# A change to a kernel

A Trainium2 kernel in raw Bass. Each change is traced through the code before it is run; then its result is given, and at the end why.

## The inputs

The reference program's inputs, by name, type and shape:

~~~text
x: float32 [50000, 128]
src: int32 [25000]
dst: int32 [25000]
edge_attr_128: float32 [25000, 128]
edge_type_8: int32 [25000]
edge_weight: float32 [25000]
L0_gnn_w1a: float32 [128, 64]
L0_gnn_b1a: float32 [64]
L0_gnn_w1b: float32 [64, 64]
L0_gnn_b1b: float32 [64]
L0_gnn_w2a: float32 [64, 256]
L0_gnn_b2a: float32 [256]
L0_gnn_w2b: float32 [256, 256]
L0_gnn_b2b: float32 [256]
L0_gnn_wl: float32 [256, 128]
L0_gnn_bl: float32 [128]
L1_gnn_bases: float32 [4, 128, 128]
L1_gnn_w_comp: float32 [8, 4]
L2_gnn_W: float32 [128, 128]
L2_gnn_bias: float32 [128]
L3_gnn_W: float32 [3, 128, 128]
L3_gnn_att_src: float32 [3, 128]
L3_gnn_att_dst: float32 [3, 128]
L3_gnn_W_e: float32 [3, 128, 128]
L3_gnn_att_edge: float32 [3, 128]
L3_gnn_bias: float32 [3, 128]
L3_gnn_ln_gamma: float32 [3, 128]
L3_gnn_ln_beta: float32 [3, 128]
~~~

## The kernel

This version passes the check below. Parts that the changes do not touch are left out, as marked.

~~~python
from contextlib import ExitStack
import numpy as np
import concourse.bass as bass
from concourse import mybir
F32 = mybir.dt.float32
I32 = mybir.dt.int32
BF16 = mybir.dt.bfloat16
ALU = mybir.AluOpType
ACT = mybir.ActivationFunctionType
AXX = mybir.AxisListType.X
N = 50000
E = 25000
D = 128
H = 64
CE = 127
G4 = 4
ROWP = 100
CHUNKS = 2 * ROWP
AG = CHUNKS // G4
SLOTS = 128 * CHUNKS
GN = 128 * G4
DG = -(-N // GN)
NPAD = DG * GN
# ... lines 24 to 30 stand in the diff
    full = (count - 1) // UN
    for i in range(UN * first):
        step(i // UN, i % UN)
    with eng.Fori(first, full) as k:
        for u in range(UN):
            step(k, u)
    for i in range(full * UN, count + lag):
        step(i // UN, i % UN)
def live(k, u, lag, count):
    return not isinstance(k, int) or 0 <= UN * k + u - lag < count
def wait(eng, sem, value):
    if not isinstance(value, int) or value > 0:
        eng.wait_ge(sem, value)
class Chain:
    def __init__(self, eng, sem, per):
        self.eng, self.sem, self.per, self.j = eng, sem, per, per
# ... lines 47 to 53 left out
    def last(self, hold=None):
        if hold:
            hold(self.eng, (self.sem, self.n * self.per + self.j))
# ... lines 57 to 61 left out
class Net:
# ... lines 63 to 65 left out
    def scope(self, phase):
        ctx = ExitStack()
        nc = self.nc
        def sb(name, shape, dt=F32):
            return ctx.enter_context(nc.sbuf_tensor(f"{phase}_{name}", shape, dt))
# ... lines 71 to 73 left out
        def sem(name):
            sems.append(nc.alloc_semaphore(name=f"{phase}_{name}"))
            return sems[-1]
# ... lines 77 to 84 left out
        def sb(n, shape, dt=F32):
            return mem.enter_context(nc.sbuf_tensor(f"{name}_{n}", shape, dt))
# ... lines 87 to 89 left out
    def allocate(self, ctx):
        nc = self.nc
        self.begun = ctx.enter_context(nc.semaphore("begun"))
        def sb(name, shape, dt=F32):
            return ctx.enter_context(nc.sbuf_tensor(name, shape, dt))
        def dram(name, rows, width, dt=F32):
            return nc.dram_tensor(name, (rows, width), dt, kind="Internal").ap()
        self.ident = sb("ident", [128, 128])
        self.iota = sb("iota", [128, 128])
        self.msgs = sb("msgs", [128, CHUNKS, XW])
        self.slot_id = sb("slot_id", [128, CHUNKS], I32)
        self.q = sb("q", [128, CHUNKS])
        self.src_i = sb("src_i", [128, CHUNKS], I32)
        self.dst_i = sb("dst_i", [128, CHUNKS], I32)
        self.own_i = sb("own_i", [128, CHUNKS], I32)
# ... lines 105 to 110 stand in the diff
        self.dis = sb("dis", [128, CHUNKS])
        self.att_s = sb("att_s", [128, CHUNKS, 3])
        self.w_edge = sb("w_edge", [128, CHUNKS])
        self.w_self = sb("w_self", [128, CHUNKS])
# ... lines 115 to 137 left out
        self.t2 = dram("t_h1", SLOTS + NPAD, H)
        self.t3 = dram("t_x1", SLOTS + NPAD, D)
        self.t4 = dram("t_x2", SLOTS + 128, D)
        self.th = [dram(f"t_gat{l}", SLOTS + NPAD, XW) for l in range(3)]
        self.x3 = dram("t_x3", SLOTS + NPAD, D)
# ... lines 143 to 149 stand in the diff
        for sem, value in waits:
            wait(eng, sem, value)
    def slots(self, t, k, u, lag=0):
        v = t[0:SLOTS, :].rearrange("(p c) f -> p c f", p=128)
        return v[:, bass.ds((UN * k + u - lag) * G4, G4), :]
    def nodes(self, t, k, u, lag=0, base=SLOTS):
        v = t[base:base + NPAD, :].rearrange("(g p j) f -> g p j f", p=128, j=G4)
        return v[bass.ds(UN * k + u - lag, 1), :, :, :].rearrange("g p j f -> p (g j) f")
    def weights_parts(self, sb, ps, sem):
# ... lines 159 to 166 left out
        loaded, ready, folded, turned, kept, made = (
            sem("w_loaded"), sem("ready"), sem("folded"), sem("w_turned"), sem("kept"), sem("made"))
        zeroed, stored, centred, columns = sem("zeroed"), sem("stored"), sem("centred"), sem("columns")
# ... lines 170 to 197 left out
        def store(sp):
            sp.wait_ge(zeroed, 1)
            sp.dma_start(self.t4[SLOTS:SLOTS + 128, :], spread[:, 3, :]).then_inc(stored, 16)
            sp.wait_ge(loaded, 16 * len(loads))
            sp.wait_ge(stored, 16)
        def fill(pool):
# ... lines 204 to 206 left out
            nc.gpsimd.memset(spread[:, 3, :], 0.0).then_inc(zeroed, 1)
            nc.gpsimd.memset(begin[:], 0.0).then_inc(self.begun, 1)
            pool.wait_ge(ready, 3)
            nc.gpsimd.affine_select(out=self.ident[:], in_=self.ident[:], compare_op=ALU.not_equal,
                                    fill=1.0, base=0, pattern=[[-1, 128]],
                                    channel_multiplier=1).then_inc(ready, 1)
# ... lines 213 to 269 left out
        def turn(pe):
# ... lines 271 to 276 left out
            nc.tensor.transpose(p_x[:, 3 * D:4 * D], wgr[:], self.ident[:]).then_inc(turned, 1)
# ... lines 278 to 294 left out
    def segments_parts(self, sb, ps, sem):
        nc, a = self.nc, self.a
        whole = E // RE
# ... lines 298 to 305 left out
        deg_tmp = sb("nodes", [128, NPAD // 128], I32)
# ... lines 307 to 309 left out
        loaded, cleared, told, v, turned, rows_done, gone = (
            sem("loaded"), sem("cleared"), sem("told"), sem("v"), sem("turned"), sem("rows_done"), sem("gone"))
# ... lines 312 to 324 left out
        def load(sp):
            sp.wait_ge(cleared, 4)
            for dst, src in dst_loads + other_loads:
                sp.dma_start(dst, src).then_inc(loaded, 16)
# ... lines 329 to 342 stand in the diff
            nc.gpsimd.memset(raw[:].rearrange("p a b -> p (a b)"), 0).then_inc(cleared, 1)
            nc.gpsimd.memset(wr[:], 0.0).then_inc(cleared, 1)
            nc.gpsimd.memset(row[:].rearrange("p a b -> p (a b)"), 0.0).then_inc(cleared, 1)
        def tell(pool):
            nc.gpsimd.iota(halves(pos[:]), pattern=[[0, 2], [1, 128]], base=0, channel_multiplier=0,
                           allow_small_or_imprecise_dtypes=True).then_inc(told, 1)
            nc.gpsimd.iota(deg_tmp[:], pattern=[[1, NPAD // 128]], base=SLOTS,
                           channel_multiplier=NPAD // 128).then_inc(told, 1)
# ... lines 351 to 356 stand in the diff
        def find(dve):
            count = [0]
            def after(ins):
                count[0] += 1
# ... lines 361 to 367 stand in the diff
            at = lambda t: halves(t[:])[:, :, 1:128]
            nc.vector.tensor_tensor(at(start), cur, halves(dstf[:, 0:RE]), ALU.not_equal).then_inc(v, 1)
            nc.vector.tensor_tensor(at(self.end), cur, halves(dstf[:, 2:RE + 2]), ALU.not_equal).then_inc(v, 1)
            nc.vector.tensor_copy(halves(row[:, 0])[:, :, 1:128], halves(raw[:, 0])).then_inc(v, 1)
            nc.vector.tensor_scalar(halves(row[:, 1])[:, :, 1:128], cur, float(N - 1), None, ALU.min).then_inc(v, 1)
            nc.vector.tensor_copy(halves(row[:, 3])[:, :, 1:128], halves(wr[:])).then_inc(v, 1)
            nc.vector.tensor_copy(halves(row[:, 4])[:, :, 1:128], halves(raw[:, 1])).then_inc(v, 1)
            count[0] += 6
            dve.wait_ge(v, count[0])
            nc.vector.tensor_scalar(self.notend[:], self.end[:], -1.0, 1.0, ALU.mult, ALU.add).then_inc(v, 1)
            nc.vector.tensor_scalar(self.startneg[:], start[:], -BIG, None, ALU.mult).then_inc(v, 1)
            nc.vector.tensor_scalar(halves(row[:, 2])[:, :, 1:128], cur, float(-FAR), None, ALU.add).then_inc(v, 1)
            nc.vector.tensor_tensor(tmp[:], self.end[:], pos[:], ALU.mult).then_inc(v, 1)
            count[0] += 4
            dve.wait_ge(v, count[0])
# ... lines 383 to 403 left out
            dve.wait_ge(turned, 1)
            both = lambda t: t.rearrange("q (p j) -> q j p", j=2)
            of = lambda n: p[n][:, 0:CHUNKS].rearrange("q (j p) -> q j p", j=2)
            nc.vector.tensor_copy(both(self.src_i[:]), of(0)).then_inc(v, 1)
            nc.vector.tensor_copy(both(self.dst_i[:]), of(1)).then_inc(v, 1)
            nc.vector.tensor_copy(both(self.own_i[:]), of(2)).then_inc(v, 1)
            nc.vector.tensor_copy(both(wcol[:]), of(3)).then_inc(v, 1)
            nc.vector.tensor_copy(both(ty[:]), of(4)).then_inc(v, 1)
            nc.vector.tensor_copy(both(self.q[:]), of(5)).then_inc(v, 1)
            nc.vector.tensor_copy(self.flag_rows[:].rearrange("o a b -> o (a b)"), p[6][0:1, 0:2 * ROWP]).then_inc(v, 1)
# ... lines 414 to 420 stand in the diff
            for n in range(6):
                for j in range(2):
                    nc.tensor.transpose(p[n][:, j * ROWP:(j + 1) * ROWP], row[:, n, j * 128:(j + 1) * 128], idp)
            nc.tensor.transpose(p[6][0:1, 0:ROWP], self.preneg[:, 255:256], idp)
            nc.tensor.transpose(p[6][0:1, ROWP:2 * ROWP], self.open[:, 0:1], idp).then_inc(turned, 1)
# ... lines 426 to 428 left out
        ctx, sb, ps, sem = self.scope("st")
# ... lines 430 to 456 left out
    def gather_group(self, pool, k, u, count, idx, stage, staged, table, ring, width, arrived, freed, **bound):
        nc = self.nc
        def put(k, u):
            if not isinstance(k, int) or k > 0:
                pool.wait_ge(arrived[u], 16 * G4 * k)
            i = UN * k + u
            nc.gpsimd.tensor_copy(stage[:, u, :], idx[:, bass.ds(i * G4, G4)]).then_inc(staged, 1)
# ... lines 464 to 468 left out
        self.hold(pool, (staged, i + 1), *freed(k, u))
        for j in range(G4):
            nc.gpsimd.indirect_dma_start(
                out=ring[:, u, j, 0:width], out_offset=None, in_=table,
                in_offset=bass.IndirectOffsetOnAxis(ap=stage[:, u, j:j + 1], axis=0), **bound).then_inc(arrived[u], 16)
    def resident_gather(self, idx, table, width, arrived, chunks=range(CHUNKS), **bound):
        for c in chunks:
# ... lines 476 to 520 stand in the diff
        if part == 0:
            for j in range(G4):
                last = nc.vector.bn_stats(out=st[:, j, :], in_=rows(j))
            chain.put(last)
        elif part == 1:
            chain.last(self.hold)
# ... lines 527 to 538 left out
    def norm_apply(self, out, rows, rs, nb, tiles=range(G4)):
        for j in tiles:
            last = self.nc.scalar.activation(out[:, j, :], rows[:, j, :], ACT.Identity,
                                             bias=nb[:, j:j + 1], scale=rs[:, j:j + 1])
# ... lines 543 to 549 stand in the diff
            x = sb("x", [128, UN, G4, D])
            xt = sb("xt", [D, GN]); ha = sb("ha", [D, GN // 2]); ht = sb("ht", [D, GN // 2]); hh = sb("hh", [D, 2, 2, GN])
            h1 = sb("h1", [128, 2, G4, H])
            r = sb("r", [128, 2, G4, D]); x1 = sb("x1", [128, 2, G4, D]); v = sb("v", [128, 2, G4, D])
            x3 = sb("x3", [128, 2, G4, D]); x3t = sb("x3t", [D, GN]); h0 = sb("h0", [128, 2, G4, XW])
# ... lines 555 to 561 left out
            arrived = [sem(f"arrived{u}") for u in range(UN)]
            out2, out3, outx, outh = ([sem(f"{n}{u}") for u in range(2)] for n in ("out2_", "out3_", "outx_", "outh_"))
            names = ("pe_xt", "act_xt", "pe_a", "act_a", "pe_b", "act_b", "pe_h1", "dve_h1", "pe_c", "act_c",
                     "pe_o", "dve_r", "dve_inv", "act_rs", "dve_nb", "act_x1", "dve_v", "dve_inv2", "act_rs2",
# ... lines 566 to 571 stand in the diff
                def step(k, u):
                    i = UN * k + u
                    if live(k, u, 0, DG):
                        wait(sp, s["dve_r"], i - UN + 1)
                        if isinstance(i, int) and i == DG - 1:
                            sp.dma_start(x[0:last_rows, u], a["x"][(DG - 1) * GN:N, :].rearrange("(p j) f -> p j f", j=G4)).then_inc(arrived[u], 16)
                        else:
                            t = a["x"][0:(DG - 1) * GN, :].rearrange("(g p j) f -> g p j f", p=128, j=G4)
                            sp.dma_start(x[:, u], t[bass.ds(i, 1)].rearrange("g p j f -> p (g j) f")).then_inc(arrived[u], 16)
                    for lag, done, table, rows, sems in ((2, "dve_h1", self.t2, h1, out2), (5, "act_x1", self.t3, x1, out3),
                                                         (7, "act_x3", self.x3, x3, outx), (9, "dve_h0", self.th[0], h0, outh)):
                        if live(k, u, lag, DG):
                            w = (u - lag) % 2
                            sp.wait_ge(s[done], i - lag + 1)
                            sp.dma_start(self.nodes(table, k, u, lag), rows[:, w]).then_inc(sems[w], 16)
                steps(sp, DG, 9, step, 3)
                for o in (out2, out3, outx, outh):
                    self.all_stored(sp, o, DG)
# ... lines 590 to 597 stand in the diff
                    i = UN * k + u
                    def folded(tiles):
                        if live(k, u, 2, DG):
                            if tiles[0] == 0:
                                pe.wait_ge(s["act_c"], i - 1)
                                wait(pe, s["dve_r"], i - 2)
# ... lines 604 to 617 left out
                    if live(k, u, 1, DG):
                        self.hold(pe, (s["act_a"], i), (s["dve_h1"], i - 1))
                        nc.tensor.matmul(p_b[:, 0:256], self.w1b2[:], ha[:], start=True, stop=True).then_inc(s["pe_b"], 1)
                    if live(k, u, 0, DG):
                        pe.wait_ge(arrived[u], 16 * (k + 1))
# ... lines 623 to 633 left out
                    if live(k, u, 0, DG):
                        pe.wait_ge(s["act_xt"], i + 1)
                        wait(pe, s["act_a"], i)
                        for b in range(2):
                            m = nc.tensor.matmul(p_a[b * H:(b + 1) * H, 0:256], self.w1a[:], xt[:, b * 256:(b + 1) * 256], start=True, stop=True)
                        m.then_inc(s["pe_a"], 1)
# ... lines 640 to 652 left out
            def _(act):
                def step(k, u):
# ... lines 655 to 663 left out
                    if live(k, u, 1, DG):
                        act.wait_ge(s["pe_b"], i)
                        wait(act, s["pe_c"], i - 1)
                        wait(act, s["pe_h1"], i - 1)
                        nc.scalar.activation(ht[:], p_b[:, 0:256], ACT.Relu, bias=self.b1b2[:]).then_inc(s["act_b"], 1)
                    if live(k, u, 0, DG):
                        act.wait_ge(s["pe_xt"], i + 1)
                        wait(act, s["pe_a"], i)
# ... lines 672 to 704 left out
            def _(dve):
                link1 = Chain(dve, s["link1"], 7)
                link2 = Chain(dve, s["link2"], 3)
                def step(k, u):
# ... lines 709 to 735 left out
                    if live(k, u, 3, DG):
# ... lines 737 to 739 left out
                        nc.vector.tensor_tensor(r[:, w3 % 2].rearrange("p a b -> p (a b)"), p_o[:],
                                                x[:, w3].rearrange("p a b -> p (a b)"), ALU.add).then_inc(s["dve_r"], 1)
                    rows_out(0)
                    if live(k, u, 3, DG):
                        dve.wait_ge(s["dve_r"], i - 2)
# ... lines 745 to 776 left out
    def select_group(self, m, k, u, lag, weight=None, tiles=range(G4)):
# ... lines 778 to 795 left out
    def ring_gather(self, nc, pool, sb, sem, idx, table, width, ring, arrived, freeing, per, count=AG, **bound):
# ... lines 797 to 803 left out
    def stored(self, eng, sems, k, u, lag):
        n = UN * k + u - lag
        if len(sems) == UN:
            if not isinstance(n, int):
                eng.wait_ge(sems[(u - lag) % UN], 16 * (k + (u - lag) // UN))
            elif n >= UN:
                eng.wait_ge(sems[n % UN], 16 * (n // UN))
        elif not isinstance(n, int):
            eng.wait_ge(sems[(u - lag) % 2], 16 * (2 * k + (u - lag) // 2))
        elif n >= 2:
            eng.wait_ge(sems[n % 2], 16 * (n // 2))
    def stored_rows(self, eng, sem, times):
        wait(eng, sem, 16 * G4 * times)
    def all_stored(self, eng, sems, count):
        for w, sem in enumerate(sems):
            eng.wait_ge(sem, 16 * ((count + len(sems) - 1 - w) // len(sems)))
    def hidden(self, g):
        t = self.msgs[0:H].rearrange("p (g c) f -> p g (c f)", c=G4)
# ... lines 822 to 835 stand in the diff
            rows = sb("rows", [128, UN + 1, G4, D]); tr = sb("tr", [D, 2, GN]); et_c = sb("et_c", [128, CHUNKS, 3])
            pick = sb("pick", [128, 8, CHUNKS])
            tmp = pick[:, 0:3]; e4, sums = (xd[0:ROWP, 2 * n:2 * n + 2].rearrange("p a b c -> p (a b c)").rearrange("p (n k) -> p n k", n=4) for n in range(2))
# ... lines 839 to 865 stand in the diff
                        wait(sp, s["pe_e"], i - UN + 1)
                        if isinstance(i, int) and i == 0:
                            sp.wait_ge(s["blank"], 2)
                            sp.dma_start(rows[1:128, 0, 0, :], attr[0:CE, :]).then_inc(s["first_e"], 16)
                            sp.dma_start(rows[:, 0, 1:G4, :], bass.AP(tensor=attr.tensor, offset=(CE - 1) * D,
                                                                      ap=[[D, 128], [CE * D, G4 - 1], [1, D]])).then_inc(arrivede[0], 16)
                        elif isinstance(i, int) and i == AG - 1:
                            sp.dma_start(rows[0:tail + 1, UN, 0, :], attr[i * G4 * CE - 1:E, :]).then_inc(s["last_e"], 16)
                        else:
                            v = bass.AP(tensor=attr.tensor, offset=(G4 * CE - 1) * D,
                                        ap=[[G4 * CE * D, AG - 2], [D, 128], [CE * D, G4], [1, D]])
                            sp.dma_start(rows[:, u], v[bass.ds(i - 1, 1)].rearrange("g p j f -> p (g j) f")).then_inc(arrivede[u], 16)
                    if live(k, u, 3, AG):
                        w = (u - 3) % 2
                        sp.wait_ge(s["dve_b"], i - 2)
                        sp.dma_start(self.slots(self.xd, k, u, 3), xb[:, w]).then_inc(outb[w], 16)
                    if live(k, u, 6, AG):
                        w = u % 2
                        sp.wait_ge(s["dve_h"], i - 5)
                        sp.dma_start(self.slots(self.t2, k, u, 6), h1[:, w]).then_inc(out2[w], 16)
                steps(sp, AG, 6, step, 2)
                self.all_stored(sp, out2, AG)
                self.all_stored(sp, outb, AG)
# ... lines 889 to 895 stand in the diff
                    times = 16 * (k + (0 if u < 1 else 1))
                    if live(k, u, 1, AG):
                        wait(pe, s["dve_s"], i - 2)
                        for j in range(G4):
                            t = nc.tensor.transpose(p_t[:, w, j * D:(j + 1) * D], msg((i - 1) * G4 + j), self.ident[:])
                        t.then_inc(s["pe_t"], 1)
                    if live(k, u, 3, AG):
                        pe.wait_ge(s["dve_r"], i - 2)
# ... lines 904 to 910 stand in the diff
                        t.then_inc(s["pe_x"], 1)
                        wait(pe, s["act_e"], i - 1)
                        if isinstance(i, int) and i == AG:
                            pe.wait_ge(s["last_e"], 16)
                            g = UN
                        else:
                            if isinstance(i, int) and i == 1:
                                pe.wait_ge(s["first_e"], 16)
                            pe.wait_ge(arrivede[v], times)
# ... lines 920 to 922 left out
                        t.then_inc(s["pe_e"], 1)
                    if live(k, u, 4, AG):
                        pe.wait_ge(s["act_a"], i - 3)
                        wait(pe, s["act_b"], i - 4)
                        nc.tensor.matmul(p_b[0:H, :], self.w1b[:], ha[:], start=True, stop=True).then_inc(s["pe_b"], 1)
                    if live(k, u, 2, AG):
                        pe.wait_ge(s["act_e"], i - 1)
                        wait(pe, s["dve_e"], i - 2)
                        for j in range(G4):
                            t = nc.tensor.matmul(p_r[:, 3 * j:3 * j + 3], tr[:, u % 2, j * D:(j + 1) * D], self.ve[:], start=True, stop=True)
                        t.then_inc(s["pe_r"], 1)
                    if live(k, u, 5, AG):
                        pe.wait_ge(s["act_b"], i - 4)
# ... lines 936 to 938 left out
                        t.then_inc(s["pe_h"], 1)
                for i in range(AG + 5):
                    step(i // UN, i % UN)
                pe.wait_ge(s["dve_e"], AG)
# ... lines 943 to 953 left out
                pe.wait_ge(s["runs"], 1)
                for n in range(4):
                    t = nc.tensor.matmul(p_b[0:ROWP, n:n + 1], run4[0:1, n, 0:ROWP], one[:], start=True, stop=True)
                t.then_inc(s["pe_in"], 1)
                pe.wait_ge(s["fixed"], 1)
# ... lines 959 to 962 left out
                t.then_inc(s["pe_cols"], 1)
            @block.scalar
            def _(act):
                def step(k, u):
                    i = UN * k + u
                    if live(k, u, 1, AG):
                        act.wait_ge(s["pe_e"], i)
                        wait(act, s["pe_r"], i - 2)
                        nc.scalar.activation(tr[:, (u - 1) % 2], p_e[:], ACT.Copy).then_inc(s["act_e"], 1)
                    if live(k, u, 3, AG):
                        act.wait_ge(s["pe_a"], i - 2)
                        wait(act, s["pe_b"], i - 3)
                        nc.scalar.activation(ha[:], p_a[0:H, :], ACT.Relu, bias=self.b1a[:]).then_inc(s["act_a"], 1)
                    if live(k, u, 4, AG):
                        act.wait_ge(s["pe_b"], i - 3)
                        nc.scalar.activation(self.hidden(i - 4), p_b[0:H, :], ACT.Relu, bias=self.b1b[:]).then_inc(s["act_b"], 1)
# ... lines 979 to 982 left out
            def _(dve):
                count = [0]
                def after(ins):
# ... lines 986 to 991 stand in the diff
                    nc.vector.tensor_scalar(pick[:, r], self.ty[:], float(r), None, ALU.is_equal).then_inc(s["mix"], 1)
                nc.vector.memset(one[:], 1.0).then_inc(s["mix"], 1)
                nc.vector.memset(run4[:], 0.0).then_inc(s["mix"], 1)
                count[0] += 10
                dve.wait_ge(s["mix"], count[0])
# ... lines 997 to 1002 left out
                def step(k, u):
                    i = UN * k + u
                    if live(k, u, 2, AG):
                        dve.wait_ge(s["pe_x"], i - 1)
                        dve.wait_ge(s["dve_s"], i - 1)
                        wait(dve, s["pe_a"], i - 3)
                        nc.vector.tensor_tensor(rt[:, u % 2], p_x[:], at[:, u % 2], ALU.add).then_inc(s["dve_r"], 1)
                    if live(k, u, 1, AG):
                        v, w = (u - 1) % UN, (u - 1) % 2
                        dve.wait_ge(s["pe_t"], i)
                        dve.wait_ge(arrivedf[v], 16 * (k + (0 if u < 1 else 1)))
                        wait(dve, s["dve_r"], i - 2)
                        if isinstance(i, int) and i == 1:
                            first = 0.0
                        else:
                            self.hold(dve, (s["dve_s"], i - 1))
# ... lines 1019 to 1025 stand in the diff
                        dve.wait_ge(s["pe_r"], i - 1)
                        nc.vector.tensor_copy(et_c[:, bass.ds((i - 2) * G4, G4), :],
                                              p_r[:, 0:3 * G4].rearrange("p (c l) -> p c l", l=3)).then_inc(s["dve_e"], 1)
                    if live(k, u, 5, AG):
                        w = (u - 5) % 2
                        dve.wait_ge(s["pe_h"], i - 4)
                        self.stored(dve, out2, k, u, 5)
# ... lines 1033 to 1039 left out
                dve.wait_ge(s["mix"], count[0])
# ... lines 1041 to 1050 left out
                last.then_inc(s["runs"], 1)
                dve.wait_ge(s["pe_in"], 1)
# ... lines 1053 to 1056 left out
                last.then_inc(s["fixed"], 1)
                dve.wait_ge(s["pe_cols"], 1)
                for n in range(4):
                    nc.vector.tensor_copy(self.deg[:, :, n].rearrange("q (p j) -> q j p", j=2),
                                          p_t[:, n // 2, (n % 2) * 256:(n % 2) * 256 + CHUNKS].rearrange("q (j p) -> q j p", j=2)).then_inc(s["mix"], 1)
                count[0] += 4
                dve.wait_ge(s["mix"], count[0])
# ... lines 1064 to 1068 left out
                dve.wait_ge(s["fin"], 3)
                for l in range(3):
                    nc.vector.tensor_tensor(self.deg[:, :, 1 + l], self.deg[:, :, 1 + l], tmp[:, 1, :], ALU.mult).then_inc(s["fin"], 1)
# ... lines 1072 to 1077 stand in the diff
        ctx, sb, ps, sem = self.scope("dg")
# ... lines 1079 to 1087 stand in the diff
        with ctx:
            ring = sb("ring", [128, UN, G4, H]); xd = sb("xd", [128, UN, G4, D]); fl = sb("fl", [128, UN, GN], BF16)
            at = sb("at", [H, 2, GN]); rt = sb("rt", [H, 2, GN])
            hh = sb("hh", [D, 2, 2, GN]); y = sb("y", [128, UN, G4, D]); x1 = sb("x1", [128, 2, G4, D])
# ... lines 1092 to 1098 left out
            out3 = [sem(f"out3_{u}") for u in range(2)]
# ... lines 1100 to 1104 left out
            def _(pool):
                self.ring_gather(nc, pool, sb, sem, self.row_i, self.t2, H, ring, garr, s["pe_t"], 1)
            @block.sync
            def _(sp):
                def step(k, u):
                    i = UN * k + u
                    if live(k, u, 0, AG):
                        wait(sp, s["dve_s"], i - UN + 1)
                        f = self.flags[bass.ds(i * GN, GN)].rearrange("(o n) -> o n", o=1).to_broadcast([128, GN])
                        sp.dma_start(fl[:, u], f).then_inc(arrivedf[u], 16)
                    if live(k, u, 3, AG):
                        w = (u - 3) % UN
                        wait(sp, s["dve_y"], i - 3 - UN + 1)
                        sp.dma_start(xd[:, w], self.slots(self.xd, k, u, 3)).then_inc(arrivedx[w], 16)
                    if live(k, u, 8, AG):
                        w = u % 2
                        sp.wait_ge(s["act_x1"], i - 7)
                        sp.dma_start(self.slots(self.t3, k, u, 8), x1[:, w]).then_inc(out3[w], 16)
# ... lines 1123 to 1125 left out
            def _(pe):
                def step(k, u):
# ... lines 1128 to 1138 left out
                    def first(t):
                        if live(k, u, 3, AG):
                            if t == 0:
                                pe.wait_ge(s["dve_r"], i - 2)
# ... lines 1143 to 1145 left out
                    if live(k, u, 1, AG):
# ... lines 1147 to 1150 left out
                        t.then_inc(s["pe_t"], 1)
# ... lines 1152 to 1216 left out
                        nc.vector.tensor_tensor_scan(at[:, w], fl[0:H, f], p_t[0:H, w], start, ALU.mult, ALU.add).then_inc(s["dve_s"], 1)
# ... lines 1218 to 1220 left out
                        nc.vector.tensor_tensor(rt[:, u % 2], self.hidden(i - 2), at[:, u % 2], ALU.add).then_inc(s["dve_r"], 1)
# ... lines 1222 to 1230 left out
    def phase_rgcn(self):
        nc = self.nc
        ctx, sb, ps, sem = self.scope("rg")
        with ctx:
            ring = sb("ring", [128, UN, G4, D]); x1 = sb("x1", [128, UN, G4, D])
# ... lines 1236 to 1241 left out
            arrived = [sem(f"arrived{u}") for u in range(UN)]
            outx = [sem(f"outx_{u}") for u in range(UN)]; outz = [sem(f"outz_{u}") for u in range(2)]
# ... lines 1244 to 1248 left out
            def _(pool):
                stage = sb("g_stage", [128, UN, G4], I32)
                staged = sem("g_staged")
                def step(k, u):
# ... lines 1253 to 1256 left out
                    if live(k, u, 8, AG):
# ... lines 1258 to 1260 left out
                        else:
                            times = n // 2 if isinstance(n, int) else 2 * k + (u - 8) // 2
# ... lines 1263 to 1437 left out
    def gat_rows_out(self, rows, p_h, inv=None, half=(0, 1)):
# ... lines 1439 to 1445 left out
    def gat_att(self, rows, p_h, group, half=(0, 1)):
# ... lines 1447 to 1450 left out
    def phase_gcn(self):
        nc = self.nc
        ctx, sb, ps, sem = self.scope("gc")
        with ctx:
            ring = sb("ring", [128, UN, G4, D]); x2 = sb("x2", [128, UN, G4, D]); fl = sb("fl", [128, UN, GN], BF16)
# ... lines 1456 to 1460 left out
            arrived = [sem(f"arrived{u}") for u in range(UN)]
            arrivedf = [sem(f"arrivedf{u}") for u in range(UN)]
            outx = [sem(f"outx_{u}") for u in range(UN)]; outh = [sem(f"outh_{u}") for u in range(2)]
# ... lines 1464 to 1469 left out
                self.ring_gather(nc, pool, sb, sem, self.row4_i, self.t4, D, ring, garr, s["pe_t"], 1)
# ... lines 1471 to 1563 left out
                        nc.vector.tensor_tensor(x2[:, w], x2[:, w], self.each(self.bg[:]), ALU.add).then_inc(s["dve_b"], 1)
# ... lines 1565 to 1584 left out
                        nc.vector.tensor_tensor_scan(at[:, w], fl[:, f], p_t[:, w], start, ALU.mult, ALU.add).then_inc(s["dve_s"], 1)
# ... lines 1586 to 1596 left out
    def phase_gat_nodes(self, layer):
        nc = self.nc
        last_layer = layer == 2
        ctx, sb, ps, sem = self.scope(f"n{layer}")
        with ctx:
# ... lines 1602 to 1604 left out
            arrived = [sem(f"arrived{u}") for u in range(UN)]
            outs = [sem(f"outs{u}") for u in range(UN)]
            got = sem("got")
# ... lines 1608 to 1745 left out
    def phase_gat_weights(self, layer):
        nc = self.nc
        ctx, sb, ps, sem = self.scope(f"s{layer}")
        with ctx:
# ... lines 1750 to 1801 left out
            def _(dve):
                count = [0]
                def after(ins):
                    count[0] += 1
                    ins.then_inc(v, 1)
                    dve.wait_ge(v, count[0])
# ... lines 1808 to 1886 left out
    def phase_gat_sums(self, layer):
        nc = self.nc
        last_layer = layer == 2
        ctx, sb, ps, sem = self.scope(f"a{layer}")
        with ctx:
# ... lines 1892 to 1895 left out
            arrived = [sem(f"arrived{u}") for u in range(UN)]
# ... lines 1897 to 1934 left out
            if last_layer:
                @block.gpsimd
                def _(pool):
                    def step(k, u):
                        i = UN * k + u
                        if live(k, u, 8, AG):
# ... lines 1941 to 1944 left out
                            for j in range(G4):
                                nc.gpsimd.indirect_dma_start(
                                    out=self.out, out_offset=bass.IndirectOffsetOnAxis(ap=stage[:, u, j:j + 1], axis=0),
                                    in_=res[:, u, j, :], in_offset=None, bounds_check=N - 1,
                                    oob_is_err=False).then_inc(outs[u], 16)
# ... lines 1950 to 2032 left out
                        nc.vector.tensor_tensor_scan(tt[:, v], fl[:, v], p_t[:, v % 2], first, ALU.mult, ALU.add).then_inc(s["dve_s"], 1)
# ... lines 2034 to 2104 left out
~~~

## The check

Each version is built for the chip and then run in the instruction-level simulator with its race detector on. The run must end, and the outputs must be finite and agree with the reference within bounds. A version can fail by a data race, a semaphore race, a deadlock, NaN or inf, wrong values, a read of memory that it has not written, or a refusal by the build. The simulator fills memory that was never written with NaN and refuses most reads of bytes that still belong to an earlier tile. The race detector takes semaphore waits and drains, with what follows from them, as order. Queue order serves between TensorE's matmuls and transposes, except in the row-tile case below; on another engine it does not order a compute instruction's write after an earlier compute instruction's read, whatever the distance. It also counts as data races, when nothing orders them, two engines on one PSUM bank and 32-partition quadrant, reads included; two matmuls from different row tiles of one tiling mode into one bank and quadrant; and two Pool instructions in which different Q7 cores both read or both write the same 16 partitions, the cores being counted from each operand's start partition. A wait on an engine's compute instruction covers its earlier compute instructions. Most reads of SBUF or PSUM bytes last written under another tensor's name are refused, padding included.

## Change 1, to the kernel above

~~~diff
--- before.py
+++ after.py
@@ -24,7 +24,7 @@
 XW = D + 4
 RE = 2 * CE
 EPS = 1e-5
-FAR = 65535
+FAR = 1 << 17
 BIG = 1e30
 UN = 4
 def steps(eng, count, lag, step, first=1):
@@ -105,6 +105,7 @@
         self.row_i = sb("row_i", [128, CHUNKS], I32)
         self.row4_i = sb("row4_i", [128, CHUNKS], I32)
         self.zero_id = sb("zero_id", [128, CHUNKS], I32)
+        self.put_i = sb("put_i", [128, CHUNKS], I32)
         self.ty = sb("ty", [128, CHUNKS]); self.wcol = sb("wcol", [128, CHUNKS]); self.wcomp = sb("wcomp", [128, 8, 4])
         self.coef = sb("coef", [128, 4, CHUNKS])
         self.deg = sb("deg", [128, CHUNKS, 4])
@@ -143,7 +144,7 @@
         self.xd = dram("t_xd", SLOTS, D)
         self.x2 = dram("t_x2s", SLOTS, D)
         self.flags = nc.dram_tensor("t_flags", (SLOTS,), BF16, kind="Internal").ap()
-        self.where = dram("t_where", NPAD, 1, I32)
+        self.where = dram("t_where", NPAD + SLOTS, 1, I32)
     def hold(self, eng, *waits):
         waits = [(sem, v if isinstance(v, int) else eng.to_reg(v)) for sem, v in waits]
         eng.wait_ge(self.begun, 1)
@@ -329,14 +330,11 @@
             sp.dma_start(wcomp[:], a["L1_gnn_w_comp"].rearrange("(o r) b -> o r b", o=1).to_broadcast([128, 8, 4])).then_inc(loaded, 16)
         def store(sp, zeroes):
             sp.wait_ge(told, 2)
-            sp.dma_start(self.where.rearrange("(p t) o -> p (t o)", p=128), deg_tmp[:]).then_inc(gone, 16)
+            sp.dma_start(self.where[0:NPAD].rearrange("(p t) o -> p (t o)", p=128), deg_tmp[:]).then_inc(gone, 16)
             sp.wait_ge(zeroes, 16)
-            for n in range(2):
-                sp.dma_start(self.msgs[0:1, n * ROWP:(n + 1) * ROWP, 0:D],
-                             self.t4[SLOTS:SLOTS + ROWP, :].rearrange("(o c) f -> o c f", o=1)).then_inc(gone, 16)
             sp.wait_ge(flagged, 1)
             sp.dma_start(self.flags.rearrange("(p k) -> p k", p=ROWP), goes16[:]).then_inc(gone, 16)
-            sp.wait_ge(gone, 64)
+            sp.wait_ge(gone, 32)
             sp.wait_ge(loaded, 16 * n_loads)
         def clear(pool):
             nc.gpsimd.memset(dst_raw[:], FAR).then_inc(cleared, 1)
@@ -351,6 +349,8 @@
             nc.gpsimd.iota(self.slot_id[:], pattern=[[1, CHUNKS]], base=0,
                            channel_multiplier=CHUNKS).then_inc(told, 1)
             nc.gpsimd.iota(self.zero_id[:], pattern=[[0, CHUNKS]], base=SLOTS, channel_multiplier=1).then_inc(told, 1)
+            nc.gpsimd.iota(self.put_i[:], pattern=[[1, CHUNKS]], base=NPAD,
+                           channel_multiplier=CHUNKS).then_inc(told, 1)
             nc.gpsimd.memset(self.end[:], 0.0).then_inc(told, 1)
             nc.gpsimd.memset(start[:], 0.0).then_inc(told, 1)
             nc.gpsimd.memset(self.startneg[:], 0.0).then_inc(told, 1)
@@ -361,7 +361,7 @@
                 ins.then_inc(v, 1)
                 dve.wait_ge(v, count[0])
             dve.wait_ge(loaded, 16 * n_loads)
-            dve.wait_ge(told, 7)
+            dve.wait_ge(told, 8)
             after(nc.vector.tensor_copy(dstf[:], dst_raw[:]))
             after(nc.vector.memset(dstf[0:1, 0:1], -1.0))
             cur = halves(dstf[:, 1:RE + 1])
@@ -414,7 +414,10 @@
             count[0] += 7
             dve.wait_ge(v, count[0])
             after(nc.vector.tensor_scalar(self.flag_goes[:], self.flag_rows[:, 0, :], -1.0, None, ALU.is_gt))
-            after(nc.vector.memset(self.src_i[0:1, :], FAR))
+            nc.vector.memset(self.src_i[0:1, :], 0).then_inc(v, 1)
+            nc.vector.tensor_tensor(self.put_i[:], self.own_i[:], self.put_i[:], ALU.min).then_inc(v, 1)
+            count[0] += 2
+            dve.wait_ge(v, count[0])
         def turn(pe):
             pe.wait_ge(rows_done, 1)
             idp = self.ident[0:ROWP, 0:ROWP]
@@ -476,45 +479,41 @@
             self.nc.gpsimd.indirect_dma_start(
                 out=self.msgs[:, c, 0:width], out_offset=None, in_=table,
                 in_offset=bass.IndirectOffsetOnAxis(ap=idx[:, c:c + 1], axis=0), **bound).then_inc(arrived, 16)
-    def slot_gathers(self, pool, ring, sem):
+    def slot_gathers(self, pool, ring, sem, arrived, turned, copied):
         nc, a = self.nc, self.a
         got, mapped = sem("g_got"), sem("g_mapped")
-        arrived, stored = ([sem(f"g_{n}{u}") for u in range(UN)] for n in ("arrived", "stored"))
-        lag = 2
-        self.msgs_got = got
-        self.rows_stored = [(stored[u], 16 * ((AG - u + UN - 1) // UN)) for u in range(UN)]
-        self.resident_gather(self.src_i, a["x"], D, got, bounds_check=N - 1, oob_is_err=False)
-        for i in range(AG + lag):
-            if i < AG:
-                u = i % UN
-                if i >= UN:
-                    self.hold(pool, (stored[u], 16 * (i // UN)))
-                for j in range(G4):
-                    nc.gpsimd.indirect_dma_start(
-                        out=ring[:, u, j, :], out_offset=None, in_=a["x"],
-                        in_offset=bass.IndirectOffsetOnAxis(ap=self.dst_i[:, i * G4 + j:i * G4 + j + 1], axis=0)).then_inc(arrived[u], 16)
-            if i >= lag:
-                n = i - lag
-                pool.wait_ge(arrived[n % UN], 16 * G4 * (n // UN + 1))
-                pool.dma_start(self.slots(self.xd, n // UN, n % UN), ring[:, n % UN]).then_inc(stored[n % UN], 16)
+        self.map_taken, self.zeroed = sem("g_taken"), sem("g_zeroed")
+        def rows(i):
+            u = i % UN
+            if i >= UN:
+                pool.wait_ge(turned, i - UN + 1)
+                pool.wait_ge(copied, i - UN + 1)
+            for j in range(G4):
+                nc.gpsimd.indirect_dma_start(
+                    out=ring[:, u, j, :], out_offset=None, in_=a["x"],
+                    in_offset=bass.IndirectOffsetOnAxis(ap=self.dst_i[:, i * G4 + j:i * G4 + j + 1], axis=0)).then_inc(arrived[u], 16)
+        def look(c):
+            nc.gpsimd.indirect_dma_start(
+                out=self.row_i[:, c:c + 1], out_offset=None, in_=self.where,
+                in_offset=bass.IndirectOffsetOnAxis(ap=self.src_i[:, c:c + 1], axis=0)).then_inc(self.map_taken, 16)
+        self.resident_gather(self.src_i, a["x"], D, got)
         for c in range(CHUNKS):
             nc.gpsimd.indirect_dma_start(
-                out=self.where, out_offset=bass.IndirectOffsetOnAxis(ap=self.own_i[:, c:c + 1], axis=0),
-                in_=self.slot_id[:, c:c + 1], in_offset=None, bounds_check=N - 1, oob_is_err=False).then_inc(mapped, 16)
-        for row_store, times in self.rows_stored:
-            pool.wait_ge(row_store, times)
+                out=self.where, out_offset=bass.IndirectOffsetOnAxis(ap=self.put_i[:, c:c + 1], axis=0),
+                in_=self.slot_id[:, c:c + 1], in_offset=None).then_inc(mapped, 16)
+        for i in range(UN):
+            rows(i)
         pool.wait_ge(got, 16 * CHUNKS)
+        for n in range(2):
+            pool.dma_start(self.msgs[0:1, n * ROWP:(n + 1) * ROWP, 0:D],
+                           self.t4[SLOTS:SLOTS + ROWP, :].rearrange("(o c) f -> o c f", o=1)).then_inc(self.zeroed, 16)
         pool.wait_ge(mapped, 16 * CHUNKS)
-    def map_gathers(self, pool, sem):
-        nc = self.nc
-        self.map_taken, blank = sem("g_taken"), sem("g_blank")
-        nc.gpsimd.memset(self.row_i[:], SLOTS + N).then_inc(blank, 1)
-        pool.wait_ge(blank, 1)
-        for c in range(CHUNKS):
-            nc.gpsimd.indirect_dma_start(
-                out=self.row_i[:, c:c + 1], out_offset=None, in_=self.where,
-                in_offset=bass.IndirectOffsetOnAxis(ap=self.src_i[:, c:c + 1], axis=0),
-                bounds_check=N - 1, oob_is_err=False).then_inc(self.map_taken, 16)
+        ahead = CHUNKS - (AG - UN)
+        for c in range(ahead):
+            look(c)
+        for i in range(UN, AG):
+            rows(i)
+            look(ahead + i - UN)
         pool.wait_ge(self.map_taken, 16 * CHUNKS)
     def norm_part(self, part, rows, st, mv, inv, chain):
         nc = self.nc
@@ -543,7 +542,7 @@
         return last
     def each(self, row):
         return row.rearrange("p (o f) -> p o f", o=1).to_broadcast([128, G4, row.shape[1]])
-    def dense_part(self, block, sem, ring, pool_sem):
+    def dense_part(self, block, sem, pool_program):
         nc, a = self.nc, self.a
         mem, sb, ps = self.part("de")
         with mem:
@@ -566,6 +565,7 @@
                      "dve_nb2", "act_x3", "pe_x3t", "act_x3t", "pe_h0", "dve_h0", "link1", "link2", "cleared")
             s = {n: sem(n) for n in names}
             last_rows = (N - (DG - 1) * GN) // G4
+            self.dense_stores = out2, out3, outx, outh
             @block.sync
             def _(sp):
                 sp.wait_ge(s["cleared"], 1)
@@ -590,8 +590,7 @@
             @block.gpsimd
             def _(pool):
                 nc.gpsimd.memset(x[:].rearrange("p a b c -> p (a b c)"), 0.0).then_inc(s["cleared"], 1)
-                self.slot_gathers(pool, ring, pool_sem)
-                self.map_gathers(pool, pool_sem)
+                pool_program(pool)
             @block.tensor
             def _(pe):
                 def step(k, u):
@@ -822,14 +821,14 @@
         if isinstance(g, int):
             return t[:, g, 0:GN]
         return t[:, bass.ds(g, 1), 0:GN].rearrange("p o f -> p (o f)")
-    def gin1_part(self, block, sem):
+    def gin1_part(self, block, sem, xd, arrived, turned, copied):
         nc, a = self.nc, self.a
         mem, sb, ps = self.part("g1")
         attr = a["edge_attr_128"]
         tail = E - (AG - 1) * G4 * CE
         assert 0 < tail < CE
         with mem:
-            xd = sb("xd", [128, UN, G4, D]); fl = sb("fl", [128, UN, GN], BF16)
+            fl = sb("fl", [128, UN, GN], BF16)
             at = sb("at", [D, 2, GN]); rt = sb("rt", [D, 2, GN]); ha = sb("ha", [H, GN]);
             xb = sb("xb", [128, 2, G4, D])
             h1 = sb("h1", [128, 2, G4, H])
@@ -839,27 +838,22 @@
             edge4 = sb("edge4", [1, 4, ROWP]); run4 = sb("run4", [1, 4, ROWP + 1]); in4 = sb("in4", [ROWP, 4]); one = sb("one", [1, 1])
             p_t = ps("p_t", (128, 2, 512)); p_x, p_e, p_r, p_a, p_b, p_h = (
                 ps(n) for n in ("p_x", "p_e", "p_r", "p_a", "p_b", "p_h"))
-            arrived = [sem(f"arrived{u}") for u in range(UN)]
             arrivedf = [sem(f"arrivedf{u}") for u in range(UN)]
             arrivede = [sem(f"arrivede{u}") for u in range(UN)]
             out2 = [sem(f"out2_{u}") for u in range(2)]; outb = [sem(f"outb_{u}") for u in range(2)]
-            names = ("pe_t", "pe_x", "pe_e", "pe_r", "pe_a", "pe_b", "pe_h", "act_e", "act_a", "act_b", "dve_s", "dve_r", "dve_e",
+            names = ("pe_t", "pe_e", "pe_r", "pe_a", "pe_b", "pe_h", "act_e", "act_a", "act_b", "dve_s", "dve_r", "dve_e",
                      "dve_h", "fin", "root", "least", "blank", "first_e", "last_e", "mix", "pe_rows", "rows4", "pe_ends",
-                     "runs", "pe_in", "fixed", "pe_cols", "dve_b", "blank_rows")
+                     "runs", "pe_in", "fixed", "pe_cols", "blank_rows")
             s = {n: sem(n) for n in names}
+            s["pe_x"], s["dve_b"] = turned, copied
             idp = self.ident[0:ROWP, 0:ROWP]
             msg = lambda c: self.msgs[:, bass.ds(c, 1), 0:D].rearrange("p o f -> p (o f)")
             @block.sync
             def _(sp):
                 sp.dma_start(self.t2[SLOTS + N:SLOTS + N + 128, :], self.t4[SLOTS:SLOTS + 128, 0:H]).then_inc(s["blank_rows"], 16)
-                for row_store, times in self.rows_stored:
-                    sp.wait_ge(row_store, times)
                 def step(k, u):
                     i = UN * k + u
                     if live(k, u, 0, AG):
-                        wait(sp, s["pe_x"], i - UN + 1)
-                        wait(sp, s["dve_b"], i - UN + 1)
-                        sp.dma_start(xd[:, u], self.slots(self.xd, k, u)).then_inc(arrived[u], 16)
                         wait(sp, s["dve_s"], i - UN + 1)
                         f = self.flags[bass.ds(i * GN, GN)].rearrange("(o n) -> o n", o=1).to_broadcast([128, GN])
                         sp.dma_start(fl[:, u], f).then_inc(arrivedf[u], 16)
@@ -889,7 +883,7 @@
                 sp.wait_ge(s["blank_rows"], 16)
             @block.tensor
             def _(pe):
-                pe.wait_ge(self.msgs_got, 16 * CHUNKS)
+                pe.wait_ge(self.zeroed, 32)
                 def step(k, u):
                     i = UN * k + u
                     v, w = (u - 1) % UN, (u - 1) % 2
@@ -904,7 +898,7 @@
                         wait(pe, s["act_a"], i - 3)
                         nc.tensor.matmul(p_a[0:H, :], self.w1a[:], rt[:, (u - 3) % 2], start=True, stop=True).then_inc(s["pe_a"], 1)
                     if live(k, u, 1, AG):
-                        pe.wait_ge(arrived[v], times)
+                        pe.wait_ge(arrived[v], G4 * times)
                         wait(pe, s["dve_r"], i - 1)
                         for j in range(G4):
                             t = nc.tensor.transpose(p_x[:, j * D:(j + 1) * D], xd[:, v, j, :], self.ident[:])
@@ -986,6 +980,8 @@
                     count[0] += 1
                     ins.then_inc(s["mix"], 1)
                     dve.wait_ge(s["mix"], count[0])
+                for stores in self.dense_stores:
+                    self.all_stored(dve, stores, DG)
                 nc.vector.memset(rows[:, 0, 0, :], 0.0).then_inc(s["blank"], 1)
                 nc.vector.memset(rows[:, UN].rearrange("p b c -> p (b c)"), 0.0).then_inc(s["blank"], 1)
                 for r in range(8):
@@ -1019,7 +1015,7 @@
                             first = at[:, u % 2, GN - 1:GN]
                         nc.vector.tensor_tensor_scan(at[:, w], fl[:, v], p_t[:, w], first, ALU.mult, ALU.add).then_inc(s["dve_s"], 1)
                     if live(k, u, 2, AG):
-                        dve.wait_ge(arrived[(u - 2) % UN], 16 * (k + (0 if u < 2 else 1)))
+                        dve.wait_ge(arrived[(u - 2) % UN], 16 * G4 * (k + (0 if u < 2 else 1)))
                         self.stored(dve, outb, k, u, 2)
                         nc.vector.tensor_tensor(xb[:, u % 2], xd[:, (u - 2) % UN], self.each(self.bc[:]), ALU.add).then_inc(s["dve_b"], 1)
                     if live(k, u, 2, AG):
@@ -1072,6 +1068,8 @@
                 dve.wait_ge(s["root"], 1)
                 nc.vector.tensor_tensor(self.dis[:], self.dis[:], tmp[:, 2, :], ALU.mult).then_inc(s["fin"], 1)
                 dve.wait_ge(self.map_taken, 16 * CHUNKS)
+                nc.vector.memset(self.row_i[0:1, :], SLOTS + N).then_inc(s["least"], 1)
+                dve.wait_ge(s["least"], 1)
                 nc.vector.tensor_tensor(self.row4_i[:], self.row_i[:], self.zero_id[:], ALU.min).then_inc(s["least"], 1)
     def phase_dense_gin1(self):
         nc = self.nc
@@ -1079,9 +1077,10 @@
         with ctx:
             ring = sb("g_ring", [128, UN, G4, D])
             block = ctx.enter_context(nc.Block())
-            self.dense_part(block, lambda n: sem("de_" + n), ring, sem)
-            nc.multi_engine_barrier([e.engine for e in (nc.sync, nc.tensor, nc.scalar, nc.vector)])
-            self.gin1_part(block, lambda n: sem("g1_" + n))
+            arrived = [sem(f"g_arrived{u}") for u in range(UN)]
+            turned, copied = sem("g1_turned"), sem("g1_copied")
+            self.dense_part(block, lambda n: sem("de_" + n), lambda pool: self.slot_gathers(pool, ring, sem, arrived, turned, copied))
+            self.gin1_part(block, lambda n: sem("g1_" + n), ring, arrived, turned, copied)
     def phase_gin2(self):
         nc = self.nc
         ctx, sb, ps, sem = self.scope("g2")
~~~

### Trace

1. Hunks in order.
- `FAR` goes from 65535 to 131072. It feeds `dst_raw`, `row[:, 2]` and `own_i`.
- `put_i` is a new [128, 200] int32 SBUF tensor. `where` grows to `NPAD + SLOTS` rows.
- `store`: the two `msgs` DMAs go, and the `gone` wait falls from 64 to 32.
- `tell`: one more iota, with `told` going 7 to 8. `find`: `src_i` row 0 becomes 0, and `put_i = min(own_i, put_i)`.
- `slot_gathers`: merged with `map_gathers`. Target rows stay in `ring`, and `g_zeroed`, `turned` and `copied` are new.
- `dense_part`: takes a pool program and exposes `dense_stores`.
- `gin1_part`: `xd` is the gather ring, its SP loads go, `arrived` waits are multiplied by G4, PE starts on `zeroed`, and DVE starts on `dense_stores`.
- The tail adds a memset of `row_i[0:1]`. The four-engine barrier between the parts goes.

2. Constants: GN = 512, DG = 98, NPAD = 50176, SLOTS = 25600, AG = 50. `put_i` starts as 50176 + 200p + c, so its last value is 50176 + 25599 = 75775. `where` has 75776 rows. Is every scatter index in bounds without `bounds_check`? An owned node gives min(node, ≥50176) = node, below 50000. A slot without an owner should carry FAR = 131072 and takes its private row. The old 65535 would have lost to part of that range, so the new FAR is needed. All values stay under 2^24, exact in the Vector engine's fp32. The lines that finish `row[:, 2]` (383 to 403) are left out. The printed `cur - FAR` and the former reliance on skipping fit `end * (cur - FAR) + FAR`.

3. `told` increments: pos, deg_tmp, slot_id, zero_id, put_i, end, start, startneg make 8, matching `dve.wait_ge(told, 8)`. The min reads `own_i` after the wait that follows the seven copies, and its output is covered by `count[0] += 2`. `deg_tmp` is still the second iota, so `told` 2 holds. `gone` counts the `where` and flags DMAs: 32.

4. `src_i`: `raw` is cleared to 0, so padding edges hold 0, and partition 0 is set to 0. All gathers from `x` are in bounds. Partition 0 of `msgs` now receives x[0]. It must be zero before PE reads it. The Pool engine waits `got` 3200, then issues two DMAs of [1, 100, 128] incrementing `zeroed` to 32, and PE begins with `pe.wait_ge(self.zeroed, 32)`. That wait also covers the gathers, because the zeroing is issued after them. The Trainium skill's DMA page orders such a pair only by the full semaphore count, and the full count is waited both times.

5. The map: 200 scatters bring `mapped` to 3200, waited before any `look`. `ahead` = 200 − 46 = 154, so columns 0..153 are looked up first. Then i = 4..49 gives 154..199. All 200 columns of `row_i` are written on all partitions, so losing its memset leaves no hole. Partition 0 holds where[0] until DVE waits `map_taken` 3200, writes SLOTS + N, waits `least` 1 and takes the minimum. Is `least` already 1 there? The only printed earlier use is the final min; lines 1064 to 1068 are left out.

6. The ring. Group g is transposed at PE step g+1, making `turned` g+1, and copied at DVE step g+2, making `copied` g+1. `rows(4)` reuses slot 0 and waits both for 1. `rows(49)` reuses group 45 and waits for 46. PE at i=1 waits 4·16·1 = 64 on `arrived[0]`. At i=4 (k=1, u=0) v=3 and the wait is 64 for group 3. At i=50 (k=12, u=2) v=1 and the wait is 64·13 for group 49, the 13th on slot 1. DVE's `k + (0 if u < 2 else 1)` gives 13 for group 49 at i=51. Each semaphore gets its next group only after both readers pass, so no count mixes.

7. Can the Pool engine stop everything? Before `rows(4)` it has issued groups 0..3 and both zeroing DMAs. PE needs `zeroed` and `arrived[0]`, and DVE needs dense stores that do not depend on the gathers. `turned` and `copied` therefore reach 1. The Pool memset that releases dense work runs first. No cycle shows.

8. `self.xd` no longer receives raw rows from Pool. SP still stores `xb` for every group after `dve_b`, so all 50 groups are written. The deleted `rows_stored` waits guarded only the removed traffic. The deleted `xd` frees 8 KiB against 800 bytes for `put_i`, so space shrinks.

9. The removed barrier, engine by engine. SP ends dense with `all_stored` for four families, 16·49 = 784 each, so its loads follow all dense work feeding those stores. DVE waits the same before `memset(rows...)`. ACT's first write follows `pe_e`, which follows `first_e` and `arrivede` from SP. The buffers overlaid by these three are therefore free. `t2` blank rows also follow the `out2` stores on SP.

10. PE is different: `zeroed` says nothing about dense DVE work. At i=1, `dve_s` is not waited, and it writes `p_t[:, 0]`, then `p_x` after `arrived[0]`, both possible before SP's gate at `p_e`. Which dense PSUM reads could be open? The chain names suggest the last `pe_h0` follows the last `act_x3t`, hence the ACT evacuations and the earlier DVE ones. The final `dve_h0` read of the h0 banks follows `pe_h0` and no printed PE wait covers it. A conflict needs those banks to coincide with `p_t` half 0 or `p_x`.

11. Is that coincidence shown? The dense PSUM allocations (555 to 561) and the end of its PE stream (640 to 652) are left out. If the two-bank h0 result sits in the last banks, nothing meets. If it is allocated first, as `p_t` is here, PE's write and DVE's read have no order. The PSUM page counts that as a collision by bank and quadrant. This remains open rather than established.

12. Correction to the worry about SBUF on PE: its early reads are `msgs`, `ring` and `ident`, allocated outside the parts, so only PSUM is exposed.

13. Weighing: indices, counts, zeroing and ring reuse all close. The riskiest new access is the ring overwrite by `rows(i)`, closed by `pool.wait_ge(turned, i - UN + 1)` and `pool.wait_ge(copied, i - UN + 1)`. The remaining exposure is PE's first transposes against the last dense DVE read, dependent on unseen bank placement. It would be a data race if met. The printed lines do not establish it, so the forecast is a pass with modest confidence.

Verdict before the run: it passes the check (chance of passing: 60 in 100).

### Result

The version passed the check. It also gave the right result on a Trainium2 chip.

## Why change 1 passed

A near version failed with a data race:

~~~text
RaceCondition: Single-core race (core 0)
WRITE(t_where) without proper synchronization with prior op WRITE(t_where) that updates dg_g_mapped to 16, but this WRITE only waited on dg_g_mapped >= 0. Both are SDMA packets (numbered per (queue, engine) ring, over the whole run, in the order their producers registered them): prior is packet #200 on SWDGE queue 0 (qPoolDynamic) engine 0; current is packet #201 on SWDGE queue 0 (qPoolDynamic) engine 0: same ring (engine 0), but no packet from #200 up to (not including) #201 carries DMB or WB, and a bit on the later packet itself orders nothing before it. Remedy: DMB or WB on the earlier pack [cut]
[cut]
~~~

From that version to this one (the hunks that bear on the fault; 3 others are left out):

~~~diff
--- before.py
+++ after.py
@@ -25,5 +25,5 @@
 RE = 2 * CE
 EPS = 1e-5
-FAR = 65535
+FAR = 1 << 17
 BIG = 1e30
 UN = 4
@@ -145,5 +145,5 @@
         self.x2 = dram("t_x2s", SLOTS, D)
         self.flags = nc.dram_tensor("t_flags", (SLOTS,), BF16, kind="Internal").ap()
-        self.where = dram("t_where", NPAD, 1, I32)
+        self.where = dram("t_where", NPAD + SLOTS, 1, I32)
     def hold(self, eng, *waits):
         waits = [(sem, v if isinstance(v, int) else eng.to_reg(v)) for sem, v in waits]
@@ -331,5 +331,5 @@
         def store(sp, zeroes):
             sp.wait_ge(told, 2)
-            sp.dma_start(self.where.rearrange("(p t) o -> p (t o)", p=128), deg_tmp[:]).then_inc(gone, 16)
+            sp.dma_start(self.where[0:NPAD].rearrange("(p t) o -> p (t o)", p=128), deg_tmp[:]).then_inc(gone, 16)
             sp.wait_ge(zeroes, 16)
             sp.wait_ge(flagged, 1)
@@ -350,5 +350,6 @@
                            channel_multiplier=CHUNKS).then_inc(told, 1)
             nc.gpsimd.iota(self.zero_id[:], pattern=[[0, CHUNKS]], base=SLOTS, channel_multiplier=1).then_inc(told, 1)
-            nc.gpsimd.iota(self.put_i[:], pattern=[[0, CHUNKS]], base=N, channel_multiplier=1).then_inc(told, 1)
+            nc.gpsimd.iota(self.put_i[:], pattern=[[1, CHUNKS]], base=NPAD,
+                           channel_multiplier=CHUNKS).then_inc(told, 1)
             nc.gpsimd.memset(self.end[:], 0.0).then_inc(told, 1)
             nc.gpsimd.memset(start[:], 0.0).then_inc(told, 1)
~~~

The easiest place to break was the map scatter. With `bounds_check` gone, every slot without an owner writes `where` too, and the 200 scatters have no wait among them. They are safe only if no row is named twice. The line that ensures it is the iota for `put_i` with `pattern=[[1, CHUNKS]], base=NPAD`, `channel_multiplier=CHUNKS`: slot (p, c) gets row 50176 + 200p + c, at most 75775, inside the enlarged `where`. `FAR = 1 << 17` is above all of them, so `ALU.min` keeps the private row; 65535 would have replaced every row above it and merged them.

The near version used `pattern=[[0, CHUNKS]], base=N`, `channel_multiplier=1`. Ownerless slots of partition p then shared row 50000 + p in every column. The message names two writes of `t_where`, the prior one bringing `dg_g_mapped` to 16 and the later having waited only for 0: likely the scatters of columns 0 and 1. The deciding rule is in the message (same ring, nothing orders the packets), and the Trainium skill's DMA page agrees that two DMAs through one engine are not ordered. No printed line reads those shared rows, since lookups go by source node, so on a chip the near fault probably changed only unread rows (not run).

The trace in hindsight. Step 2 decided it: ownerless slots take "its private row" and the new FAR is needed. It argued from bounds, though, and did not ask whether two scatters share a row; step 13 ranked the ring overwrite above it.

Step 5, "The only printed earlier use is the final min", is false: that min comes after `dve.wait_ge(s["least"], 1)`, so no printed increment of `least` precedes the memset.

The other counts hold on recount: 75775, `told` 8, `gone` 32, `ahead` 154, 46 for `rows(49)`, 64 × 13 = 832, 784.

Steps 2, 5, 10 and 11 rested partly on left-out lines. The passing version still has the PSUM exposure of steps 10 and 11 as printed; the pass shows that the checker finds no unordered pair there.

To carry over. When scatters that skipped out-of-range indices get dummy rows instead, check that each dummy row is unique across all scatters in flight, not only inside one, and that the sentinel lies above the largest dummy row when a minimum selects between them.
